# A change to a kernel

A Trainium2 kernel in raw Bass. Each change is traced through the code before it is run; then its result is given, and at the end why.

## The inputs

From the reference program:

~~~python
kernel_name = 'mk_vit_tower_cls_d2_tok_img768_r4_a4e19a'
~~~

The reference program's inputs, by name, type and shape:

~~~text
x: float32 [16, 3, 128, 128]
cls_tok: float32 [1, 1, 192]
L0_tok_ln1_g: float32 [768]
L0_tok_ln1_b: float32 [768]
L0_tok_W: float32 [768, 192]
L0_tok_b: float32 [192]
L0_tok_ln2_g: float32 [192]
L0_tok_ln2_b: float32 [192]
L0_attn_Wq: float32 [192, 192]
L0_attn_Wk: float32 [192, 192]
L0_attn_Wv: float32 [192, 192]
L0_attn_Wo: float32 [192, 192]
L0_ffn_attn_q: float32 [4, 192, 768]
L0_ffn_attn_k: float32 [4, 192, 768]
L0_ffn_attn_v: float32 [4, 192, 768]
L0_ffn_attn_o: float32 [4, 768, 192]
L0_ffn_ffn_wi: float32 [4, 192, 768]
L0_ffn_ffn_wo: float32 [4, 768, 192]
L0_ffn_ln1: float32 [4, 192]
L0_ffn_ln2: float32 [4, 192]
L0_ffn_ln_f: float32 [192]
L0_ffn_rel_emb: float32 [32, 12]
L0_ffn_gate_w: float32 [2, 192, 8]
L0_ffn_moe_w1: float32 [2, 8, 192, 768]
L0_ffn_moe_w2: float32 [2, 8, 768, 192]
L1_attn_sc_token: float32 [1, 196, 192]
L1_attn_W_qkv: float32 [192, 576]
L1_attn_W_proj: float32 [192, 192]
L1_attn_b_proj: float32 [192]
L1_ffn_w_fc_sh: float32 [192, 192]
L1_ffn_w_proj_sh: float32 [192, 192]
L1_ffn_w1: float32 [8, 192, 192]
L1_ffn_w2: float32 [8, 192, 192]
L1_ffn_router_w: float32 [8, 192]
L1_ffn_balance_bias: float32 [8]
~~~

## The kernel

This version passes the check below. Parts that the changes do not touch are left out, as marked.

~~~python
import numpy as np
import concourse.bass as bass
from concourse import mybir
from contextlib import ExitStack
F32 = mybir.dt.float32
U32 = mybir.dt.uint32
ALU = mybir.AluOpType
ACT = mybir.ActivationFunctionType
AX = mybir.AxisListType
ds = bass.ds
IMAGES, SIDE, PATCH, COLORS = 16, 8, 16, 3
D, DP = 192, 96
N = SIDE * SIDE + 1
GI = 4
G = IMAGES // GI
T = GI * N
HEADS, DH, DK = 12, 16, 64
F = 768
FC = F // 128
E = 8
SC = 196
SCH = SC // 2
HB = 6
NBUCKETS, MAX_DISTANCE = 32, 128
def bucket_one_hot():
    rel = np.arange(N - 1, -N, -1)
    nb, exact = NBUCKETS // 2, NBUCKETS // 4
    n = np.abs(rel)
    scale = np.float32(np.log(MAX_DISTANCE / exact))
    large = exact + (np.log(np.maximum(n, 1).astype(np.float32) / np.float32(exact)) / scale
                     * np.float32(nb - exact)).astype(np.int32)
    bucket = (rel > 0) * nb + np.where(n < exact, n, np.minimum(large, nb - 1))
    return (np.arange(NBUCKETS)[:, None] == bucket[None, :]).astype(np.float32)
class Count:
    LEAD = 4
    def __init__(self, sem, per):
        self.sem, self.per = sem, per
    def at(self, step, n):
        return (step + self.LEAD) * self.per + n
def vit_tower(nc, a, out):
    ctx = ExitStack()
    with ctx:
        def sb(name, shape, dt=F32):
            return ctx.enter_context(nc.sbuf_tensor(name, shape, dt))
        def ps(name, shape):
            return ctx.enter_context(nc.psum_tensor(name, shape, F32))
        counts = {}
        def count(name, engine, per=1):
            c = Count(ctx.enter_context(nc.semaphore(name)), per)
            counts.setdefault(engine, []).append(c)
            return c
        def sem(name):
            return ctx.enter_context(nc.semaphore(name))
# ... lines 54 to 70 left out
        kT = sb("kT", [128, FC, T])
        ctxT = qT
        v = sb("v", [N, GI, F])
        P = sb("P", [N, GI, HEADS * N])
        PT = sb("PT", [N, 2, HEADS * N])
        hid = sb("hid", [128, 2, FC, T])
# ... lines 77 to 79 left out
        biasq = sb("biasq", [N, HEADS * N])
        ident = sb("ident", [128, 128])
        ones = sb("ones", [DP, DP])
        eps5 = sb("eps5", [128, 1])
        eps6 = sb("eps6", [128, 1])
        onec = sb("onec", [128, 1])
        sel = sb("sel", [E, E, 128])
        cwT = sb("cwT", [E, T])
        mx = sb("mx", [N, GI, HEADS])
        sm = sb("sm", [N, GI, HEADS])
        lg = sb("lg", [N, GI, E])
        top = sb("top", [N, GI, E])
        idx = sb("idx", [N, GI, E], U32)
# ... lines 93 to 100 left out
        def part(p, *shape):
            n = int(np.prod(shape))
            x = moe[0:p, at[0]:at[0] + n]
            at[0] += n
            assert at[0] <= E * (2 * F + FC * D)
            names = "abcd"[:len(shape)]
            return x.rearrange(f"p ({' '.join(names)}) -> p {' '.join(names)}",
                               **dict(zip(names, shape))) if len(shape) > 1 else x
        X = part(128, COLORS * PATCH, SIDE * PATCH)
# ... lines 110 to 131 left out
        at[0] = 0
        lq = part(DP, 2, 3 * 128)
        lk = part(DP, 2, 3 * 128)
        lv = part(DP, 2, D)
        lp = part(DP, 2, D)
        scT = part(DP, 2, SC)
        ksc = part(128, 3, SC)
        vsc = part(SCH, 2, D)
        bpr = part(DP, 2)
        PL = part(N, 2, HEADS, N + SC)
        PTo = part(N, HEADS, N)
        PTs = part(SCH, HEADS, 2, N)
        m_up = wq, wk, wv, wi
        fup = part(DP, E + 1, 2, D)
        fdn = part(DP, E + 1, 2, D)
        rtr = part(DP, 2, E)
        q3 = qT[:, 0:3, :]
        k3 = kT[:, 0:3, :]
        va = v[:, :, 0:HEADS * (DH + 1)].rearrange("p i (h d) -> p i h d", h=HEADS)
        yc = kT[0:N, 3:5, 0:D]
        cT = xn2
        xg = xn1
        pq = ps("pq", [128, 4, 512])
        pa = [pq[:, 0, :], pq[:, 1, :]]
        pb = [pq[:, 2, :], pq[:, 3, :]]
        py = ps("py", [128, 2, 512])
        pn = ps("pn", [128, 512])
        pc = ps("pc", [128, 512])
        JOBS = [("q", j) for j in range(FC)] + [("k", j) for j in range(FC)]
        JOBS += [("v", i, s) for i in range(GI) for s in range(2)]
        JOBS += [("s", i, s) for i in range(GI) for s in range(2)]
        for i in range(GI):
            JOBS += [("pt", i, 0), ("pt", i, 1)]
            if i:
                JOBS += [("pv", i - 1)]
        JOBS += [("pv", GI - 1), ("o", 0), ("o", 1)]
        def place(h, starts):
            return h % starts * (HEADS // starts) + h // starts
        def by_dve(job):
            return job[0] in "so" or (job[0] == "pt" and job[2] == 1)
        NJ = len(JOBS)
        NJD = sum(by_dve(j) for j in JOBS)
        job_at = {j: k for k, j in enumerate(JOBS)}
        s_const = sem("s_const")
# ... lines 176 to 207 left out
        a_qkv = count("a_qkv", "scalar", 6 + GI)
# ... lines 209 to 213 left out
        a_ri = count("a_ri", "vector", GI)
        a_yn = count("a_yn", "vector", GI)
# ... lines 216 to 256 left out
        b_scv = sem("b_scv")
# ... lines 258 to 260 left out
        b_qkv = count("b_qkv", "scalar", 6 + GI)
# ... lines 262 to 268 left out
        b_yn = count("b_yn", "vector", GI)
        b_yt = count("b_yt", "tensor", GI)
        b_ct = count("b_ct", "scalar", GI)
# ... lines 272 to 287 left out
        def credits(eng, name):
            for c in counts.get(name, []):
                eng.sem_inc(c.sem, c.LEAD * c.per)
        def wait(eng, c, step, n):
            eng.wait_ge(c.sem, c.at(step, n))
        def grp(x, g):
            return x[:, :, ds(g * T, T)]
        def over(x, n):
            return x.unsqueeze(1).broadcast_to([x.shape[0], n, x.shape[1]])
        def norms_before1(t):
            return n_ms.at(0, 0) + (t * 2 - 1 if not (isinstance(t, int) and t == 0) else 0)
        def norms_before2(t):
            return n_ms.at(0, 0) + t * 2 + 2
# ... lines 301 to 344 left out
            def row(name, i):
                return a[name][ds(i, 1), :, :].rearrange("l (c p) n -> p (l c) n", c=2)
            def row128(name, i):
                return a[name][ds(i, 1), :, :].rearrange("l (j p) n -> p (l j) n", p=128)
# ... lines 349 to 383 left out
            for g in range(G):
                wait(sp, r_res, g, 1)
                for c in range(2):
                    sp.dma_start(out[c * DP:(c + 1) * DP, g * T:(g + 1) * T], hT[:, c, g * T:(g + 1) * T]).then_inc(s_out, 16)
            sp.wait_ge(s_out, 16 * 2 * G)
        TW = 16 * 14
        LW = 16 * (4 + 4 + 2 + 2 * E + 1)
        @block.gpsimd
        def _(pool):
            credits(pool, "gpsimd")
            for w in (tq, tk):
                pool.memset(w, 0.0).then_inc(s_const, 1)
            pool.memset(onec[:, :], 1.0).then_inc(s_const, 1)
            pool.memset(ones[:, :], 1.0 / D).then_inc(s_const, 1)
            pool.memset(eps5[:, :], 1e-5).then_inc(s_const, 1)
            pool.memset(eps6[:, :], 1e-6).then_inc(s_const, 1)
            pool.memset(ident[:, :], 0.0).then_inc(s_const, 1)
            pool.memset(sel[:, :, :], 0.0).then_inc(s_const, 1)
            pool.memset(tmask, 0.5).then_inc(s_const, 1)
            pool.memset(v[:, :, :], 1.0).then_inc(s_const, 1)
            pool.iota(iot[:, :, :], [[0, GI], [1, E]], base=0, channel_multiplier=0,
                      allow_small_or_imprecise_dtypes=True).then_inc(s_const, 1)
            pool.wait_ge(s_const, 11)
            pool.affine_select(out=ident[:, :], in_=ident[:, :], compare_op=ALU.not_equal, fill=1.0,
                               base=0, pattern=[[-1, 128]], channel_multiplier=1).then_inc(s_const, 1)
            pool.affine_select(out=sel[:, :, :], in_=sel[:, :, :], compare_op=ALU.not_equal, fill=1.0,
                               base=0, pattern=[[-1, E], [0, 128]], channel_multiplier=1).then_inc(s_const, 1)
            pool.affine_select(out=tmask, in_=tmask, compare_op=ALU.is_gt, fill=1.0,
                               base=0, pattern=[[-1, N]], channel_multiplier=1).then_inc(s_const, 1)
            def ln_block(k):
                with pool.Fori(0, G) as g:
                    wait(pool, l_xc, k * G + g, 1)
                    pool.tensor_tensor(sqg[:, :, :], xg[:, :, :], xg[:, :, :], ALU.mult).then_inc(l_sq.sem, 1)
            ln_block(0)
            ln_block(1)
            def n1(t):
                wait(pool, y_used, t - G, 1)
                pool.wait_ge(n_ms.sem, norms_before1(t))
                u = grp(uT, t % G)
                pool.tensor_tensor(sq1[:, :, :], u, u, ALU.mult).then_inc(n_sq.sem, 1)
            def a2(t, g):
                pass
            def a1n2(layer, t, tb, gb, kind):
                if tb is not None:
                    wait(pool, j_dve, tb, NJD)
                    pool.wait_ge(n_ms.sem, norms_before2(tb))
                    pool.tensor_tensor(sqg[:, :, :], grp(uT, gb), grp(uT, gb), ALU.mult).then_inc(n_sq.sem, 1)
                if t is not None and tb is not None:
                    n1(t + 1)
                if t is not None:
                    def norm(i):
                        wait(pool, p_inv, t, i + 1)
                        pi = P[:, i, :].rearrange("p (h k) -> p h k", h=HEADS)
                        pool.tensor_tensor(pi, pi, sm[:, i, :].unsqueeze(2).broadcast_to([N, HEADS, N]),
                                           ALU.mult).then_inc(p_nrm.sem, 1)
                    for i in range(GI):
                        wait(pool, p_max, t, i + 1)
# ... lines 441 to 446 left out
            def b(kind, pair, layer, t, m, g, ta):
                pass
            wait(pool, l_done, 2 * G - 1, 1)
            t5_layers(pool, n1, a2, a1n2, b)
            with pool.Fori(0, G) as g:
                wait(pool, y_used, 4 * G - 1, 1)
                wait(pool, f_ms, g - 1, 1)
                pool.tensor_tensor(sqg[:, :, :], grp(uT, g), grp(uT, g), ALU.mult).then_inc(f_sq.sem, 1)
            wait(pool, y_done, 4 * G - 1, 1)
            for w in (lq, lk):
# ... lines 457 to 459 left out
            with pool.Fori(0, G) as g:
                for e in range(E + 1):
                    hb = hid[0:DP, e % 2, 0:2, :]
                    h2 = hid[0:DP, e % 2, 2:4, :]
                    if e == 0:
                        wait(pool, r_act, g, 2)
                        wait(pool, r_dn, g - 1, E + 1)
                        pool.tensor_tensor(h2, hb, hb, ALU.mult).then_inc(r_sqr.sem, 1)
                    else:
                        wait(pool, r_mul, g, e)
                        pool.tensor_tensor(h2, hb, h2, ALU.mult).then_inc(r_sqr.sem, 1)
        @block.scalar
        def _(act):
            credits(act, "scalar")
            act.wait_ge(s_const, 14)
            act.wait_ge(t_st, SIDE)
            act.activation(rs1, mv1[:, :, 1], ACT.Sqrt, bias=eps5[:, :]).then_inc(t_sd, 1)
            act.wait_ge(s_tw, TW)
            with act.Fori(0, SIDE // 2) as it:
                for par in range(2):
                    w = it * 2 + par
# ... lines 481 to 488 left out
                    wait(act, t_ych, w, 3)
                    act.activation(rs2[:, par:par + 1], mv2[:, par, 1:2], ACT.Sqrt, bias=eps5[:, :]).then_inc(t_ysd.sem, 1)
            def ln_block(k):
                with act.Fori(0, G) as g:
                    wait(act, l_var, k * G + g, 1)
                    act.activation(rn[:, :], pn[0:DP, 0:T], ACT.Sqrt, bias=eps5[0:DP, :]).then_inc(l_sd.sem, 1)
            ln_block(0)
            with act.Fori(0, G) as g:
                for j in range(6):
                    wait(act, a_qk, g, j + 1)
                    if j == 0:
                        wait(act, a_s, g - 1, GI)
                    act.activation((q3 if j < 3 else k3)[:, j % 3, :], pa[j % 2][:, 0:T], ACT.Copy).then_inc(a_qkv.sem, 1)
                for i in range(GI):
                    wait(act, a_v, g, i + 1)
                    act.activation(va[:, i, :, 0:DH], pb[i % 2][0:N, 0:D].rearrange("p (h d) -> p h d", h=HEADS),
                                   ACT.Copy).then_inc(a_qkv.sem, 1)
                for i in range(GI):
                    wait(act, a_s, g, i + 1)
                    act.activation(P[:, i, :].rearrange("p (b x) -> p b x", b=4), pq[0:N, :, 0:3 * N], ACT.Square,
                                   scale=0.25, bias=onec[0:N, :]).then_inc(a_sqr.sem, 1)
                for i in range(GI):
                    wait(act, a_yt, g, i + 1)
                    act.activation(cT[:, :, i * N:(i + 1) * N], pc[0:DP, 0:2 * N].rearrange("p (c n) -> p c n", c=2),
                                   ACT.Copy).then_inc(a_ct.sem, 1)
            ln_block(1)
            def n1(t):
                act.wait_ge(n_ms.sem, norms_before1(t) + 1)
                act.activation(rn[:, :], pn[0:DP, 0:T], ACT.Sqrt, bias=eps6[0:DP, :]).then_inc(n_sd.sem, 1)
            def empty(t, job, dst, src, **kw):
                wait(act, j_full, t, job_at[job] + 1)
                act.activation(dst, src, ACT.Copy).then_inc(j_act.sem, 1)
            def a2(t, g):
                for k in range(job_at[("pt", 0, 0)], NJ):
                    job = JOBS[k]
                    if by_dve(job):
                        continue
                    i = job[1]
                    if job[0] == "pt":
                        empty(t, job, PT[:, i % 2, 0:HB * N], pa[k % 2][0:N, 0:HB * N])
                    else:
                        empty(t, job, ctxT[:, :, i * N:(i + 1) * N],
                              pa[k % 2][:, 0:HB * N].rearrange("p (j n) -> p j n", j=FC))
            def relus(t, ks, kind, m):
                for k in ks:
                    if k == 0:
                        wait(act, y_done, t - 1, 1)
                    wait(act, u_full[kind], m, k + 1)
                    act.activation(hid[:, 0, k, :], pb[k % 2][:, 0:T], ACT.Relu).then_inc(h_act[kind].sem, 1)
            def a1n2(layer, t, tb, gb, kind):
                if t is not None:
# ... lines 540 to 542 left out
                if tb is not None:
                    act.wait_ge(n_ms.sem, norms_before2(tb) + 1)
                    act.activation(rn[:, :], pn[0:DP, 0:T], ACT.Sqrt, bias=eps6[0:DP, :]).then_inc(n_sd.sem, 1)
                if t is not None:
                    for i in range(GI):
# ... lines 548 to 550 left out
            def b(kind, pair, layer, t, m, g, ta):
# ... lines 552 to 558 left out
                if kind == 1:
                    wait(act, g_ch, m, 7)
                    act.activation(gw[:, :, 1:2], gw[:, :, 0:1], ACT.Exp).then_inc(g_exp.sem, 1)
                    for e in range(1, E + 1):
                        if e >= 2:
                            wait(act, d_done, m, e - 1)
                        for k in range(FC):
                            wait(act, u_full[1], m, e * FC + k + 1)
                            act.activation(hid[:, e % 2, k, :], pb[k % 2][:, 0:T], ACT.Gelu).then_inc(h_act[1].sem, 1)
            def exp(t, i):
                wait(act, p_sub, t, i + 1)
                act.activation(P[:, i, :], P[:, i, :], ACT.Exp).then_inc(p_exp.sem, 1)
            def a1n2_first(layer, t, tb, gb, kind):
                a1n2(layer, t, tb, gb, kind)
                if tb is None:
                    for i in range(GI):
                        exp(t, i)
            t5_layers(act, n1, a2, a1n2_first, b)
            with act.Fori(0, G) as g:
                wait(act, f_ms, g, 1)
                wait(act, f_res, g - 1, 1)
                act.activation(rn[:, :], pn[0:DP, 0:T], ACT.Sqrt, bias=eps6[0:DP, :]).then_inc(f_sd.sem, 1)
            ln_block(2)
            for j in range(3):
                act.wait_ge(b_sc, j + 1)
                act.activation(ksc[:, j, :], pa[j % 2][:, 0:SC], ACT.Copy).then_inc(b_scv, 1)
            for j in range(2):
                act.wait_ge(b_sc, 4 + j)
                act.activation(vsc[:, j, :], pb[j % 2][0:SCH, 0:D], ACT.Copy).then_inc(b_scv, 1)
            with act.Fori(0, G) as g:
                for j in range(6):
                    wait(act, b_qk, g, j + 1)
                    act.activation((q3 if j < 3 else k3)[:, j % 3, :], pa[j % 2][:, 0:T], ACT.Copy,
                                   scale=DH ** -0.5 if j < 3 else 1.0).then_inc(b_qkv.sem, 1)
                for i in range(GI):
                    wait(act, b_v, g, i + 1)
                    act.activation(v[:, i, 0:D], pb[i % 2][0:N, 0:D], ACT.Copy).then_inc(b_qkv.sem, 1)
                def exps(i, s):
                    wait(act, b_mx, g, HB * i + s + 1)
                    if s == 0:
                        wait(act, b_pt, g, HB * max(0, i - 1))
                    for h in (2 * s, 2 * s + 1):
                        last = act.activation(PL[:, i % 2, h, :], pq[0:N, h % 4, 0:N + SC], ACT.Exp, bias=mx[:, i, h:h + 1],
                                              accum_out=sm[:, i, h:h + 1])
                    last.then_inc(b_ex.sem, 1)
                def empty_ct(i):
                    wait(act, b_yt, g, i + 1)
                    act.activation(cT[:, :, i * N:(i + 1) * N], pc[0:DP, 0:2 * N].rearrange("p (c n) -> p c n", c=2),
                                   ACT.Copy).then_inc(b_ct.sem, 1)
                for s in range(HB):
                    exps(0, s)
                for i in range(GI):
                    for s in range(HB):
                        if i + 1 < GI:
# ... lines 613 to 617 left out
            with act.Fori(0, G) as g:
                wait(act, r_log, g, 1)
                act.activation(lg[:, :, :].rearrange("p i e -> p (i e)"), pn[0:N, 0:GI * E], ACT.Sigmoid).then_inc(r_sig.sem, 1)
                for e in range(E + 1):
                    wait(act, r_sqr, g, e - 1) if e >= 2 else wait(act, r_sqr, g - 1, E + 1)
                    for k in range(2):
                        wait(act, r_up, g, 2 * e + k + 1)
                        act.activation(hid[0:DP, e % 2, k, :], pb[k][0:DP, 0:T], ACT.Relu).then_inc(r_act.sem, 1)
        @block.vector
        def _(dve):
            credits(dve, "vector")
            nlink = [0]
            def link(ins, c, step, fixed=False):
                nlink[0] += 1
                ins.then_inc(c.sem, 1)
                wait(dve, c, step, nlink[0])
                if fixed:
                    dve.sem_inc(s_held, 1)
# ... lines 636 to 643 left out
            dve.wait_ge(t_sd, 1)
            dve.reciprocal(rs1, rs1).then_inc(t_rs, 1)
            dve.wait_ge(t_rs, 1)
            dve.wait_ge(s_tw, TW)
            with dve.Fori(0, SIDE // 2) as it:
                for par in range(2):
                    w = it * 2 + par
                    wait(dve, t_tr, w - 2, 2)
                    dve.tensor_scalar(xnt[:, par, :].rearrange("p (r q) -> p r q", q=PATCH),
                                      X[:, :, ds(w * PATCH, PATCH)],
                                      mv1[:, ds(w, 1), 0:1].rearrange("p a b -> p (a b)"), rs1[:, ds(w, 1)],
                                      ALU.subtract, ALU.mult).then_inc(t_xn.sem, 1)
                    nlink[0] = 0
                    wait(dve, t_y, w, 1)
# ... lines 658 to 662 left out
                    dve.tensor_scalar(ynt[:, par, :], ytk[:, par, :], mv2[:, par, 0:1], rs2[:, par:par + 1],
                                      ALU.subtract, ALU.mult).then_inc(t_yn.sem, 1)
                    wait(dve, t_yt, w, 1)
                    for c in range(2):
# ... lines 667 to 683 left out
            def ln_block(k):
                with dve.Fori(0, G) as g:
                    s = k * G + g
                    wait(dve, l_mean, s, 1)
                    wait(dve, l_done, s - 1, 1)
                    dve.tensor_tensor(xg[:, :, :], grp(hT, g), over(pn[0:DP, 0:T], 2), ALU.subtract).then_inc(l_xc.sem, 1)
                    wait(dve, l_sd, s, 1)
                    dve.reciprocal(rn[:, :], rn[:, :]).then_inc(l_inv.sem, 1)
                    wait(dve, l_inv, s, 1)
                    dve.tensor_tensor(grp(uT, g), xg[:, :, :], over(rn[:, :], 2), ALU.mult).then_inc(l_done.sem, 1)
            dve.wait_ge(t_cls, 1)
            ln_block(0)
            dve.wait_ge(s_const, 14)
            with dve.Fori(0, G) as g:
                wait(dve, a_v, g - 1, GI)
                wait(dve, l_done, G - 1, 1)
                dve.tensor_copy(xg[:, :, :], grp(uT, g)).then_inc(a_xg.sem, 1)
                for i in range(GI):
                    wait(dve, a_sqr, g, i + 1)
                    p = P[:, i, :].rearrange("p (h n) -> p h n", h=HEADS)
                    dve.scalar_tensor_tensor(p, p, 1.0, over(tmask, HEADS), ALU.add, ALU.mult).then_inc(a_a.sem, 1)
                for i in range(GI):
                    wait(dve, a_y, g, i + 1)
                    y = pb[i % 2][0:N, 0:HEADS * (DH + 1)].rearrange("p (h d) -> p h d", h=HEADS)
                    r = sm[:, i, :]
                    dve.reciprocal(r.unsqueeze(2), y[:, :, DH:DH + 1]).then_inc(a_ri.sem, 1)
                    wait(dve, a_ri, g, i + 1)
                    if i >= 2:
                        wait(dve, a_yt, g, i - 1)
                    dve.tensor_tensor(yc[:, i % 2, :].rearrange("p (h d) -> p h d", h=HEADS), y[:, :, 0:DH],
                                      r.unsqueeze(2).broadcast_to([N, HEADS, DH]), ALU.mult).then_inc(a_yn.sem, 1)
                wait(dve, a_o, g, 1)
                dve.tensor_tensor(grp(hT, g), grp(hT, g), py[0:DP, :, 0:T], ALU.add).then_inc(a_res.sem, 1)
            wait(dve, a_res, G - 1, 1)
            ln_block(1)
            def norm(dst, which, g, layer, nth, signal):
                dve.wait_ge(n_sd.sem, nth)
                dve.reciprocal(rn[:, :], rn[:, :]).then_inc(n_inv.sem, 1)
                dve.wait_ge(n_inv.sem, nth)
                for c in range(2):
                    last = dve.scalar_tensor_tensor(dst[:, c, :], uT[:, c, ds(g * T, T)],
                                                    lnw[:, ds(layer, 1), which, c],
                                                    rn[:, :], ALU.mult, ALU.mult)
                last.then_inc(signal.sem, 1)
            def n1(t):
                wait(dve, j_full, t - 1, job_at[("v", GI - 1, 1)] + 1)
                norm(xn1, 0, t % G, t // G, norms_before1(t) + 1, n_x1)
            def a2(t, g):
                for i in range(GI):
                    k = job_at[("pt", i, 1)]
                    wait(dve, j_full, t, k + 1)
                    dve.tensor_copy(PT[:, i % 2, HB * N:], pa[k % 2][0:N, 0:HB * N]).then_inc(j_dve.sem, 1)
                for c in range(2):
                    k = job_at[("o", c)]
                    wait(dve, j_full, t, k + 1)
                    u = uT[:, c, ds(g * T, T)]
                    dve.tensor_tensor(u, u, pa[k % 2][0:DP, 0:T], ALU.add).then_inc(j_dve.sem, 1)
            def a1n2(layer, t, tb, gb, kind):
                if tb is not None:
# ... lines 743 to 745 left out
                if t is not None:
                    def total(i):
                        wait(dve, p_exp, t, i + 1)
                        dve.reduce_sum(sm[:, i, :], P[:, i, :].rearrange("p (h k) -> p h k", h=HEADS), AX.X).then_inc(p_sum.sem, 1)
                        wait(dve, p_sum, t, i + 1)
                        dve.reciprocal(sm[:, i, :], sm[:, i, :]).then_inc(p_inv.sem, 1)
                    wait(dve, j_full, t - 1, NJ)
                    for i in range(GI):
# ... lines 754 to 790 left out
            def top2(link, src):
                for i in range(GI):
                    last = dve.max(top[:, i, :], src[:, i, :])
                link(last, fixed=True)
                for i in range(GI):
                    last = dve.max_index(idx[:, i, :], top[:, i, :], src[:, i, :])
                link(last)
                link(dve.tensor_copy(idf[:, :, :], idx[:, :, :]))
                link(dve.tensor_tensor(m1[:, :, :], iot[:, :, :], idf[:, :, 0:1].broadcast_to([N, GI, E]), ALU.is_equal))
                link(dve.tensor_tensor(m2[:, :, :], iot[:, :, :], idf[:, :, 1:2].broadcast_to([N, GI, E]), ALU.is_equal))
# ... lines 801 to 815 left out
            with dve.Fori(0, G) as g:
# ... lines 817 to 819 left out
                def maxima(i, s):
                    wait(dve, b_s, g, HB * i + s + 1)
                    b = 2 * (s % 2)
                    dve.tensor_reduce(mx[:, i, 2 * s:2 * s + 2], pq[0:N, b:b + 2, 0:N + SC], AX.X, ALU.max,
                                      negate=True).then_inc(b_mx.sem, 1)
                for s in range(HB):
                    maxima(0, s)
                for i in range(GI):
                    wait(dve, b_y, g, i)
                    for s in range(HB):
# ... lines 830 to 835 left out
                        else:
                            src, dst = py[0:N, s % 2, 0:HB * N], PTo[:, HB * (s - 4):HB * (s - 3), :]
                            dst = dst.rearrange("p h n -> p (h n)")
                        dve.tensor_copy(dst, src).then_inc(b_pe.sem, 1)
                    wait(dve, b_ex, g, HB * (i + 1))
                    dve.reciprocal(sm[:, i, :], sm[:, i, :]).then_inc(b_ri.sem, 1)
                    wait(dve, b_ri, g, i + 1)
                    wait(dve, b_y, g, i + 1)
                    wait(dve, b_yt, g, max(0, i - 1))
                    dve.tensor_tensor(yc[:, i % 2, :].rearrange("p (h d) -> p h d", h=HEADS),
                                      pn[0:N, 0:D].rearrange("p (h d) -> p h d", h=HEADS),
                                      sm[:, i, :].unsqueeze(2).broadcast_to([N, HEADS, DH]), ALU.mult).then_inc(b_yn.sem, 1)
                wait(dve, b_o, g, 1)
                for c in range(2):
                    h = hT[:, c, ds(g * T, T)]
                    dve.scalar_tensor_tensor(h, py[0:DP, c, 0:T], bpr[:, c:c + 1], h, ALU.add, ALU.add).then_inc(b_res.sem, 1)
            wait(dve, b_res, G - 1, 2)
            ln_block(3)
            with dve.Fori(0, G) as g:
# ... lines 855 to 867 left out
                assert nlink[0] == r_ch.per, nlink
                dve.tensor_tensor(cw[:, :, :], m1[:, :, :], gw[:, :, 1:2].broadcast_to([N, GI, E]), ALU.mult).then_inc(r_cw.sem, 1)
                wait(dve, r_cwt, g, 1)
                dve.tensor_copy(cwT[:, :], pn[0:E, 0:T]).then_inc(r_cws.sem, 1)
                for e in range(1, E + 1):
                    hb = hid[0:DP, e % 2, 0:2, :]
# ... lines 874 to 876 left out
                    if e >= 2:
                        wait(dve, r_dn, g, e - 1)
                    dve.tensor_tensor(h2, hb, over(pc[0:DP, 0:T], 2), ALU.mult).then_inc(r_mul.sem, 1)
                wait(dve, r_dn, g, E + 1)
                dve.tensor_tensor(grp(hT, g), grp(hT, g), py[0:DP, :, 0:T], ALU.add).then_inc(r_res.sem, 1)
        @block.tensor
        def _(pe):
            credits(pe, "tensor")
            def mm2(dst, lhs, rhs):
                for c in range(2):
                    last = pe.matmul(dst, lhs(c), rhs(c), start=c == 0, stop=c == 1)
                return last
            pe.wait_ge(s_const, 14)
            pe.wait_ge(s_tw, TW)
            with pe.Fori(0, SIDE // 2) as it:
                for par in range(2):
                    w = it * 2 + par
                    wait(pe, t_xn, w, 1)
                    for half in range(2):
# ... lines 896 to 917 left out
            def ln_block(k):
                with pe.Fori(0, G) as g:
                    s = k * G + g
                    wait(pe, l_sd, s - 1, 1)
                    mm2(pn[0:DP, 0:T], lambda c: ones[:, :], lambda c: hT[:, c, ds(g * T, T)]).then_inc(l_mean.sem, 1)
                    wait(pe, l_sq, s, 1)
                    mm2(pn[0:DP, 0:T], lambda c: ones[:, :], lambda c: sqg[:, c, :]).then_inc(l_var.sem, 1)
            pe.wait_ge(t_cls, 1)
            ln_block(0)
            pe.wait_ge(s_aw, 16 * 6)
            pe.wait_ge(t_bev, 4)
            with pe.Fori(0, G) as g:
                wait(pe, a_xg, g, 1)
                for j in range(6):
                    if j < 2:
                        wait(pe, a_sqr, g - 1, GI)
                    else:
                        wait(pe, a_qkv, g, j - 1)
                    w = tq if j < 3 else tk
                    mm2(pa[j % 2][:, 0:T], lambda c: w[:, c, (j % 3) * 128:(j % 3 + 1) * 128],
                        lambda c: xg[:, c, :]).then_inc(a_qk.sem, 1)
                for i in range(GI):
                    if i < 2:
                        wait(pe, a_yn, g - 1, GI)
                    else:
                        wait(pe, a_qkv, g, 6 + i - 1)
                    mm2(pb[i % 2][0:N, 0:D], lambda c: xg[:, c, i * N:(i + 1) * N], lambda c: tv[:, c, :]).then_inc(a_v.sem, 1)
                wait(pe, a_qkv, g, 6 + GI)
                for i in range(GI):
                    wait(pe, a_sqr, g, i)
                    for h in range(HEADS):
                        r = 32 * (h % 4)
                        last = pe.matmul(pq[0:N, h % 4, h // 4 * N:(h // 4 + 1) * N],
                                         k3[r:r + DH, h // 4, i * N:(i + 1) * N],
                                         q3[r:r + DH, h // 4, i * N:(i + 1) * N], start=True, stop=True)
                    last.then_inc(a_s.sem, 1)
                wait(pe, a_sqr, g, GI)
                for i in range(GI):
                    wait(pe, a_a, g, i + 1)
                    if i >= 2:
                        wait(pe, a_yn, g, i - 1)
                    for h in range(HEADS):
                        last = pe.matmul(pb[i % 2][0:N, h * (DH + 1):(h + 1) * (DH + 1)], P[:, i, place(h, 4) * N:(place(h, 4) + 1) * N],
                                         va[:, i, h, :], start=True, stop=True)
                    last.then_inc(a_y.sem, 1)
                for i in range(GI):
                    wait(pe, a_yn, g, i + 1)
                    wait(pe, a_ct, g, i)
                    for c in range(2):
                        last = pe.transpose(pc[0:DP, c * N:(c + 1) * N], yc[:, i % 2, c * DP:(c + 1) * DP], ident[0:N, 0:N])
# ... lines 968 to 975 left out
            def n1(t):
                pe.wait_ge(n_sq.sem, norms_before1(t) + 1)
                pe.wait_ge(n_sd.sem, norms_before1(t))
                mm2(pn[0:DP, 0:T], lambda c: ones[:, :], lambda c: sq1[:, c, :]).then_inc(n_ms.sem, 1)
            def bank_free(t, k):
                step, kk = (t, k - 2) if k >= 2 else (t - 1, NJ + k - 2)
                mine = by_dve(JOBS[kk])
                n = sum(by_dve(j) == mine for j in JOBS[:kk + 1])
                wait(pe, j_dve if mine else j_act, step, n)
            def a2(t, g):
                for k in range(job_at[("pt", 0, 0)], NJ):
# ... lines 987 to 1031 left out
            def scores(t, i):
                wait(pe, j_act, t, 2 * FC)
                for s in range(2):
                    k = job_at[("s", i, s)]
                    bank_free(t, k)
                    for hh in range(HB):
                        h = 2 * hh + s
                        r = DK * s
                        last = pe.matmul(pa[k % 2][0:N, hh * N:(hh + 1) * N],
                                         qT[r:r + DK, h // 2, i * N:(i + 1) * N],
                                         kT[r:r + DK, h // 2, i * N:(i + 1) * N], start=True, stop=True)
                    last.then_inc(j_full.sem, 1)
            def b(kind, pair, layer, t, m, g, ta):
# ... lines 1045 to 1058 left out
                def down(e, experts):
                    w = wf[:, :, :] if e == 0 else w2[:, e - 1]
                    for o in range(2):
                        for k in range(FC):
                            last = pe.matmul(py[0:DP, o, 0:T], w[:, k, o * DP:(o + 1) * DP], hid[:, e % 2, k, :],
                                             start=e == 0 and k == 0, stop=e == experts and k == FC - 1)
                    return last
# ... lines 1066 to 1088 left out
                for e in range(1, E + 1):
                    pe.matmul(pc[:, 0:T], sel[:, e - 1, :], cwT[:, :], start=True, stop=True).then_inc(c_full.sem, 1)
                    if e < E:
                        up(e + 1)
                    wait(pe, h_mul, m, 2 * e)
                    last = down(e, E)
                    last.then_inc((d_done if e < E else y_done).sem, 1)
            wait(pe, l_sd, 2 * G - 1, 1)
            t5_layers(pe, n1, a2, a1n2, b)
            with pe.Fori(0, G) as g:
                wait(pe, f_sq, g, 1)
                wait(pe, f_sd, g - 1, 1)
                mm2(pn[0:DP, 0:T], lambda c: ones[:, :], lambda c: sqg[:, c, :]).then_inc(f_ms.sem, 1)
            wait(pe, f_res, G - 1, 1)
            wait(pe, f_sd, G - 1, 1)
            ln_block(2)
            pe.wait_ge(s_lw, LW)
            for j in range(3):
                if j == 2:
                    pe.wait_ge(b_scv, 1)
                mm2(pa[j % 2][:, 0:SC], lambda c: lk[:, c, j * 128:(j + 1) * 128], lambda c: scT[:, c, :]).then_inc(b_sc, 1)
            for j in range(2):
                mm2(pb[j][0:SCH, 0:D], lambda c: scT[:, c, j * SCH:(j + 1) * SCH], lambda c: lv[:, c, :]).then_inc(b_sc, 1)
            pe.wait_ge(b_scv, 5)
            with pe.Fori(0, G) as g:
                wait(pe, b_xg, g, 1)
                for j in range(6):
                    if j < 2:
                        wait(pe, b_ex, g - 1, HB * GI)
                    else:
                        wait(pe, b_qkv, g, j - 1)
                    w = lq if j < 3 else lk
                    mm2(pa[j % 2][:, 0:T], lambda c: w[:, c, (j % 3) * 128:(j % 3 + 1) * 128],
                        lambda c: xg[:, c, :]).then_inc(b_qk.sem, 1)
                for i in range(GI):
                    if i >= 2:
                        wait(pe, b_qkv, g, 6 + i - 1)
                    mm2(pb[i % 2][0:N, 0:D], lambda c: xg[:, c, i * N:(i + 1) * N], lambda c: lv[:, c, :]).then_inc(b_v.sem, 1)
                wait(pe, b_qkv, g, 6 + GI)
                def two_scores(i, s):
                    if HB * i + s >= 2:
                        wait(pe, b_ex, g, HB * i + s - 1)
                    for h in (2 * s, 2 * s + 1):
                        r = 32 * (h % 4)
                        q = q3[r:r + DH, h // 4, i * N:(i + 1) * N]
                        pe.matmul(pq[0:N, h % 4, 0:N], q, k3[r:r + DH, h // 4, i * N:(i + 1) * N], start=True, stop=True)
                        last = pe.matmul(pq[0:N, h % 4, N:N + SC], q, ksc[r:r + DH, h // 4, :], start=True, stop=True)
                    last.then_inc(b_s.sem, 1)
                def transpose_ctx(i):
                    wait(pe, b_yn, g, i + 1)
                    wait(pe, b_ct, g, i)
                    for c in range(2):
                        last = pe.transpose(pc[0:DP, c * N:(c + 1) * N], yc[:, i % 2, c * DP:(c + 1) * DP], ident[0:N, 0:N])
                    last.then_inc(b_yt.sem, 1)
                for s in range(HB):
                    two_scores(0, s)
                for i in range(GI):
                    for s in range(HB):
                        if i + 1 < GI:
# ... lines 1148 to 1160 left out
                        else:
                            for k in range(HB):
                                last = pe.transpose(py[0:N, s % 2, k * N:(k + 1) * N], PL[:, i % 2, HB * (s - 4) + k, 0:N], ident[0:N, 0:N])
                        last.then_inc(b_pt.sem, 1)
                    wait(pe, b_pe, g, HB * (i + 1))
                    wait(pe, b_yn, g, i)
                    for h in range(HEADS):
                        dst = pn[0:N, h * DH:(h + 1) * DH]
                        pe.matmul(dst, PTo[:, h, :], v[:, i, h * DH:(h + 1) * DH], start=True, stop=False)
                        for j in range(2):
                            last = pe.matmul(dst, PTs[:, h, j, :], vsc[:, j, h * DH:(h + 1) * DH], start=False, stop=j == 1)
                    last.then_inc(b_y.sem, 1)
                transpose_ctx(GI - 1)
                wait(pe, b_ct, g, GI)
                for o in range(2):
                    last = mm2(py[0:DP, o, 0:T], lambda c: lp[:, c, o * DP:(o + 1) * DP], lambda c: cT[:, c, :])
                last.then_inc(b_o.sem, 1)
# ... lines 1178 to 1180 left out
            with pe.Fori(0, G) as g:
# ... lines 1182 to 1186 left out
                def up(e):
                    for k in range(2):
                        if e:
                            wait(pe, r_act, g, 2 * e + k - 1)
                        mm2(pb[k][0:DP, 0:T], lambda c: fup[:, e, c, k * DP:(k + 1) * DP],
                            lambda c: xg[:, c, :]).then_inc(r_up.sem, 1)
                def down(e):
                    for o in range(2):
                        for c in range(2):
                            last = pe.matmul(py[0:DP, o, 0:T], fdn[:, e, c, o * DP:(o + 1) * DP], hid[0:DP, e % 2, 2 + c, :],
                                             start=e == 0 and c == 0, stop=e == E and c == 1)
                    last.then_inc(r_dn.sem, 1)
# ... lines 1199 to 1208 left out
                for e in range(1, E + 1):
                    if e == 1:
                        wait(pe, r_mul, g - 1, E)
                    pe.matmul(pc[:, 0:T], sel[:, e - 1, :], cwT[:, :], start=True, stop=True).then_inc(r_c.sem, 1)
                    if e < E:
                        up(e + 1)
                    wait(pe, r_sqr, g, e + 1)
                    down(e)
_AS_THEY_ARE = [
# ... lines 1218 to 1222 left out
def kernel(**inputs):
# ... lines 1224 to 1242 left out
    a = {n[3:]: nc.dram_tensor(n, x.shape, _mybir.dt.from_np(x.dtype), kind="ExternalInput").ap()
         for n, x in arrays.items()}
    out = nc.dram_tensor("out_T", (D, IMAGES * N), F32, kind="ExternalOutput").ap()
# ... lines 1246 to 1249 left out
~~~

## The check

Each version is built for the chip and then run in the instruction-level simulator with its race detector on. The run must end, and the outputs must be finite and agree with the reference within bounds. A version can fail by a data race, a semaphore race, a deadlock, NaN or inf, wrong values, a read of memory that it has not written, or a refusal by the build. The simulator fills memory that was never written with NaN and refuses most reads of bytes that still belong to an earlier tile.

## Change 1, to the kernel above

~~~diff
--- before.py
+++ after.py
@@ -83,6 +83,7 @@
         eps5 = sb("eps5", [128, 1])
         eps6 = sb("eps6", [128, 1])
         onec = sb("onec", [128, 1])
+        parity = sb("parity", [128, 2])
         sel = sb("sel", [E, E, 128])
         cwT = sb("cwT", [E, T])
         mx = sb("mx", [N, GI, HEADS])
@@ -135,7 +136,7 @@
         lv = part(DP, 2, D)
         lp = part(DP, 2, D)
         scT = part(DP, 2, SC)
-        ksc = part(128, 3, SC)
+        ksc = part(128, 2, 3, SC)
         vsc = part(SCH, 2, D)
         bpr = part(DP, 2)
         PL = part(N, 2, HEADS, N + SC)
@@ -146,8 +147,8 @@
         fdn = part(DP, E + 1, 2, D)
         rtr = part(DP, 2, E)
         q3 = qT[:, 0:3, :]
-        k3 = kT[:, 0:3, :]
-        va = v[:, :, 0:HEADS * (DH + 1)].rearrange("p i (h d) -> p i h d", h=HEADS)
+        kz = hid[:, :, 0:3, :]
+        va = v[:, :, 0:4 * 64].rearrange("p i (a x) -> p i a x", a=4)
         yc = kT[0:N, 3:5, 0:D]
         cT = xn2
         xg = xn1
@@ -155,8 +156,11 @@
         pa = [pq[:, 0, :], pq[:, 1, :]]
         pb = [pq[:, 2, :], pq[:, 3, :]]
         py = ps("py", [128, 2, 512])
-        pn = ps("pn", [128, 512])
-        pc = ps("pc", [128, 512])
+        pnc = ps("pnc", [128, 2, 512])
+        pn, pc = pnc[:, 0, :], pnc[:, 1, :]
+        pv_taylor = [pq[0:N, 2 * b:2 * b + 2, :].rearrange("p b x -> p (b x)") for b in range(2)]
+        pv_shared = pnc[0:N, :, :].rearrange("p b x -> p (b x)")
+        ctx_at = 256
         JOBS = [("q", j) for j in range(FC)] + [("k", j) for j in range(FC)]
         JOBS += [("v", i, s) for i in range(GI) for s in range(2)]
         JOBS += [("s", i, s) for i in range(GI) for s in range(2)]
@@ -387,6 +391,7 @@
                     sp.dma_start(out[c * DP:(c + 1) * DP, g * T:(g + 1) * T], hT[:, c, g * T:(g + 1) * T]).then_inc(s_out, 16)
             sp.wait_ge(s_out, 16 * 2 * G)
         TW = 16 * 14
+        CONSTS = 19
         LW = 16 * (4 + 4 + 2 + 2 * E + 1)
         @block.gpsimd
         def _(pool):
@@ -394,6 +399,7 @@
             for w in (tq, tk):
                 pool.memset(w, 0.0).then_inc(s_const, 1)
             pool.memset(onec[:, :], 1.0).then_inc(s_const, 1)
+            pool.memset(parity[:, :], 0.0).then_inc(s_const, 1)
             pool.memset(ones[:, :], 1.0 / D).then_inc(s_const, 1)
             pool.memset(eps5[:, :], 1e-5).then_inc(s_const, 1)
             pool.memset(eps6[:, :], 1e-6).then_inc(s_const, 1)
@@ -403,7 +409,10 @@
             pool.memset(v[:, :, :], 1.0).then_inc(s_const, 1)
             pool.iota(iot[:, :, :], [[0, GI], [1, E]], base=0, channel_multiplier=0,
                       allow_small_or_imprecise_dtypes=True).then_inc(s_const, 1)
-            pool.wait_ge(s_const, 11)
+            pool.wait_ge(s_const, 12)
+            for slot in range(4):
+                pool.memset(parity[32 * slot:32 * slot + 32, slot % 2:slot % 2 + 1], 1.0).then_inc(s_const, 1)
+            pool.wait_ge(s_const, 16)
             pool.affine_select(out=ident[:, :], in_=ident[:, :], compare_op=ALU.not_equal, fill=1.0,
                                base=0, pattern=[[-1, 128]], channel_multiplier=1).then_inc(s_const, 1)
             pool.affine_select(out=sel[:, :, :], in_=sel[:, :, :], compare_op=ALU.not_equal, fill=1.0,
@@ -471,7 +480,7 @@
         @block.scalar
         def _(act):
             credits(act, "scalar")
-            act.wait_ge(s_const, 14)
+            act.wait_ge(s_const, CONSTS)
             act.wait_ge(t_st, SIDE)
             act.activation(rs1, mv1[:, :, 1], ACT.Sqrt, bias=eps5[:, :]).then_inc(t_sd, 1)
             act.wait_ge(s_tw, TW)
@@ -498,10 +507,15 @@
                     wait(act, a_qk, g, j + 1)
                     if j == 0:
                         wait(act, a_s, g - 1, GI)
-                    act.activation((q3 if j < 3 else k3)[:, j % 3, :], pa[j % 2][:, 0:T], ACT.Copy).then_inc(a_qkv.sem, 1)
+                    if j < 3:
+                        last = act.activation(q3[:, j, :], pa[j % 2][:, 0:T], ACT.Copy)
+                    else:
+                        for par in range(2):
+                            last = act.activation(kz[:, par, j - 3, :], pa[j % 2][:, 0:T], ACT.Copy, scale=parity[:, par:par + 1])
+                    last.then_inc(a_qkv.sem, 1)
                 for i in range(GI):
                     wait(act, a_v, g, i + 1)
-                    act.activation(va[:, i, :, 0:DH], pb[i % 2][0:N, 0:D].rearrange("p (h d) -> p h d", h=HEADS),
+                    act.activation(va[:, i, :, 0:3 * DH], pb[i % 2][0:N, 0:D].rearrange("p (a x) -> p a x", a=4),
                                    ACT.Copy).then_inc(a_qkv.sem, 1)
                 for i in range(GI):
                     wait(act, a_s, g, i + 1)
@@ -581,15 +595,21 @@
             ln_block(2)
             for j in range(3):
                 act.wait_ge(b_sc, j + 1)
-                act.activation(ksc[:, j, :], pa[j % 2][:, 0:SC], ACT.Copy).then_inc(b_scv, 1)
+                for par in range(2):
+                    last = act.activation(ksc[:, par, j, :], pa[j % 2][:, 0:SC], ACT.Copy, scale=parity[:, par:par + 1])
+                last.then_inc(b_scv, 1)
             for j in range(2):
                 act.wait_ge(b_sc, 4 + j)
                 act.activation(vsc[:, j, :], pb[j % 2][0:SCH, 0:D], ACT.Copy).then_inc(b_scv, 1)
             with act.Fori(0, G) as g:
                 for j in range(6):
                     wait(act, b_qk, g, j + 1)
-                    act.activation((q3 if j < 3 else k3)[:, j % 3, :], pa[j % 2][:, 0:T], ACT.Copy,
-                                   scale=DH ** -0.5 if j < 3 else 1.0).then_inc(b_qkv.sem, 1)
+                    if j < 3:
+                        last = act.activation(q3[:, j, :], pa[j % 2][:, 0:T], ACT.Copy, scale=DH ** -0.5)
+                    else:
+                        for par in range(2):
+                            last = act.activation(kz[:, par, j - 3, :], pa[j % 2][:, 0:T], ACT.Copy, scale=parity[:, par:par + 1])
+                    last.then_inc(b_qkv.sem, 1)
                 for i in range(GI):
                     wait(act, b_v, g, i + 1)
                     act.activation(v[:, i, 0:D], pb[i % 2][0:N, 0:D], ACT.Copy).then_inc(b_qkv.sem, 1)
@@ -603,7 +623,7 @@
                     last.then_inc(b_ex.sem, 1)
                 def empty_ct(i):
                     wait(act, b_yt, g, i + 1)
-                    act.activation(cT[:, :, i * N:(i + 1) * N], pc[0:DP, 0:2 * N].rearrange("p (c n) -> p c n", c=2),
+                    act.activation(cT[:, :, i * N:(i + 1) * N], pc[0:DP, ctx_at:ctx_at + 2 * N].rearrange("p (c n) -> p c n", c=2),
                                    ACT.Copy).then_inc(b_ct.sem, 1)
                 for s in range(HB):
                     exps(0, s)
@@ -691,9 +711,16 @@
                     dve.reciprocal(rn[:, :], rn[:, :]).then_inc(l_inv.sem, 1)
                     wait(dve, l_inv, s, 1)
                     dve.tensor_tensor(grp(uT, g), xg[:, :, :], over(rn[:, :], 2), ALU.mult).then_inc(l_done.sem, 1)
+            def own_heads(i, y, n):
+                for a0 in range(0, HEADS, n):
+                    last = dve.tensor_tensor(
+                        yc[:, i % 2, a0 * DH:(a0 + n) * DH].rearrange("p (h d) -> p h d", h=n),
+                        y[:, a0 * 64:a0 * 64 + n * (64 + DH)].rearrange("p (h x) -> p h x", x=64 + DH)[:, :, 0:DH],
+                        sm[:, i, a0:a0 + n].unsqueeze(2).broadcast_to([N, n, DH]), ALU.mult)
+                return last
             dve.wait_ge(t_cls, 1)
             ln_block(0)
-            dve.wait_ge(s_const, 14)
+            dve.wait_ge(s_const, CONSTS)
             with dve.Fori(0, G) as g:
                 wait(dve, a_v, g - 1, GI)
                 wait(dve, l_done, G - 1, 1)
@@ -704,14 +731,14 @@
                     dve.scalar_tensor_tensor(p, p, 1.0, over(tmask, HEADS), ALU.add, ALU.mult).then_inc(a_a.sem, 1)
                 for i in range(GI):
                     wait(dve, a_y, g, i + 1)
-                    y = pb[i % 2][0:N, 0:HEADS * (DH + 1)].rearrange("p (h d) -> p h d", h=HEADS)
+                    y = pv_taylor[i % 2]
                     r = sm[:, i, :]
-                    dve.reciprocal(r.unsqueeze(2), y[:, :, DH:DH + 1]).then_inc(a_ri.sem, 1)
+                    dve.reciprocal(r.unsqueeze(2), y[:, 0:HEADS * 64].rearrange("p (h x) -> p h x", x=64)[:, :, 3 * DH:3 * DH + 1]
+                                   ).then_inc(a_ri.sem, 1)
                     wait(dve, a_ri, g, i + 1)
                     if i >= 2:
                         wait(dve, a_yt, g, i - 1)
-                    dve.tensor_tensor(yc[:, i % 2, :].rearrange("p (h d) -> p h d", h=HEADS), y[:, :, 0:DH],
-                                      r.unsqueeze(2).broadcast_to([N, HEADS, DH]), ALU.mult).then_inc(a_yn.sem, 1)
+                    own_heads(i, y, 3).then_inc(a_yn.sem, 1)
                 wait(dve, a_o, g, 1)
                 dve.tensor_tensor(grp(hT, g), grp(hT, g), py[0:DP, :, 0:T], ALU.add).then_inc(a_res.sem, 1)
             wait(dve, a_res, G - 1, 1)
@@ -842,9 +869,7 @@
                     wait(dve, b_ri, g, i + 1)
                     wait(dve, b_y, g, i + 1)
                     wait(dve, b_yt, g, max(0, i - 1))
-                    dve.tensor_tensor(yc[:, i % 2, :].rearrange("p (h d) -> p h d", h=HEADS),
-                                      pn[0:N, 0:D].rearrange("p (h d) -> p h d", h=HEADS),
-                                      sm[:, i, :].unsqueeze(2).broadcast_to([N, HEADS, DH]), ALU.mult).then_inc(b_yn.sem, 1)
+                    own_heads(i, pv_shared, 4).then_inc(b_yn.sem, 1)
                 wait(dve, b_o, g, 1)
                 for c in range(2):
                     h = hT[:, c, ds(g * T, T)]
@@ -886,7 +911,7 @@
                 for c in range(2):
                     last = pe.matmul(dst, lhs(c), rhs(c), start=c == 0, stop=c == 1)
                 return last
-            pe.wait_ge(s_const, 14)
+            pe.wait_ge(s_const, CONSTS)
             pe.wait_ge(s_tw, TW)
             with pe.Fori(0, SIDE // 2) as it:
                 for par in range(2):
@@ -946,10 +971,10 @@
                 for i in range(GI):
                     wait(pe, a_sqr, g, i)
                     for h in range(HEADS):
-                        r = 32 * (h % 4)
+                        r = 64 * (h % 4 // 2)
                         last = pe.matmul(pq[0:N, h % 4, h // 4 * N:(h // 4 + 1) * N],
-                                         k3[r:r + DH, h // 4, i * N:(i + 1) * N],
-                                         q3[r:r + DH, h // 4, i * N:(i + 1) * N], start=True, stop=True)
+                                         kz[r:r + 64, h % 2, h // 4, i * N:(i + 1) * N],
+                                         q3[r:r + 64, h // 4, i * N:(i + 1) * N], start=True, stop=True)
                     last.then_inc(a_s.sem, 1)
                 wait(pe, a_sqr, g, GI)
                 for i in range(GI):
@@ -957,8 +982,8 @@
                     if i >= 2:
                         wait(pe, a_yn, g, i - 1)
                     for h in range(HEADS):
-                        last = pe.matmul(pb[i % 2][0:N, h * (DH + 1):(h + 1) * (DH + 1)], P[:, i, place(h, 4) * N:(place(h, 4) + 1) * N],
-                                         va[:, i, h, :], start=True, stop=True)
+                        last = pe.matmul(pv_taylor[i % 2][:, h * 64:(h + 1) * 64], P[:, i, place(h, 4) * N:(place(h, 4) + 1) * N],
+                                         va[:, i, h // 3, :], start=True, stop=True)
                     last.then_inc(a_y.sem, 1)
                 for i in range(GI):
                     wait(pe, a_yn, g, i + 1)
@@ -1129,16 +1154,16 @@
                     if HB * i + s >= 2:
                         wait(pe, b_ex, g, HB * i + s - 1)
                     for h in (2 * s, 2 * s + 1):
-                        r = 32 * (h % 4)
-                        q = q3[r:r + DH, h // 4, i * N:(i + 1) * N]
-                        pe.matmul(pq[0:N, h % 4, 0:N], q, k3[r:r + DH, h // 4, i * N:(i + 1) * N], start=True, stop=True)
-                        last = pe.matmul(pq[0:N, h % 4, N:N + SC], q, ksc[r:r + DH, h // 4, :], start=True, stop=True)
+                        r = 64 * (h % 4 // 2)
+                        q = q3[r:r + 64, h // 4, i * N:(i + 1) * N]
+                        pe.matmul(pq[0:N, h % 4, 0:N], q, kz[r:r + 64, h % 2, h // 4, i * N:(i + 1) * N], start=True, stop=True)
+                        last = pe.matmul(pq[0:N, h % 4, N:N + SC], q, ksc[r:r + 64, h % 2, h // 4, :], start=True, stop=True)
                     last.then_inc(b_s.sem, 1)
                 def transpose_ctx(i):
                     wait(pe, b_yn, g, i + 1)
                     wait(pe, b_ct, g, i)
                     for c in range(2):
-                        last = pe.transpose(pc[0:DP, c * N:(c + 1) * N], yc[:, i % 2, c * DP:(c + 1) * DP], ident[0:N, 0:N])
+                        last = pe.transpose(pc[0:DP, ctx_at + c * N:ctx_at + (c + 1) * N], yc[:, i % 2, c * DP:(c + 1) * DP], ident[0:N, 0:N])
                     last.then_inc(b_yt.sem, 1)
                 for s in range(HB):
                     two_scores(0, s)
@@ -1165,10 +1190,11 @@
                     wait(pe, b_pe, g, HB * (i + 1))
                     wait(pe, b_yn, g, i)
                     for h in range(HEADS):
-                        dst = pn[0:N, h * DH:(h + 1) * DH]
-                        pe.matmul(dst, PTo[:, h, :], v[:, i, h * DH:(h + 1) * DH], start=True, stop=False)
+                        dst = pv_shared[:, h * 64:(h + 1) * 64]
+                        four = slice(h // 4 * 64, h // 4 * 64 + 64)
+                        pe.matmul(dst, PTo[:, h, :], v[:, i, four], start=True, stop=False)
                         for j in range(2):
-                            last = pe.matmul(dst, PTs[:, h, j, :], vsc[:, j, h * DH:(h + 1) * DH], start=False, stop=j == 1)
+                            last = pe.matmul(dst, PTs[:, h, j, :], vsc[:, j, four], start=False, stop=j == 1)
                     last.then_inc(b_y.sem, 1)
                 transpose_ctx(GI - 1)
                 wait(pe, b_ct, g, GI)
~~~

### Trace

1. Hunks in order.
- New SBUF `parity` [128, 2].
- `ksc` doubles to (128, 2, 3, SC) in `moe`.
- `k3` (in `kT`) becomes `kz` (in `hid`); `va` becomes 4 groups of 64 columns of `v`.
- `pn`, `pc` merge into `pnc`; new views `pv_taylor[b]` (pq banks 2b, 2b+1), `pv_shared` (both pnc banks), `ctx_at = 256`.
- `CONSTS = 19`; five memsets on `s_const`, waits 12 and 16.
- ScalarE: k copies twice with `scale=parity`; `va` copy; `ksc` twice; `empty_ct` reads pc 256:386.
- VectorE: `own_heads`; reciprocal from `pv_taylor`.
- TensorE: score contraction 64 rows; PV outputs 64 wide in both phases; `transpose_ctx` writes pc 256:386.

2. `s_const`. First batch: tq, tk, onec, parity, ones, eps5, eps6, ident, sel, tmask, v, iota = 12, matching the wait. Four parity memsets give 16, three `affine_select` give 19 = `CONSTS`. The wait at 12 orders the zero fill before the ones. Counts agree.

3. Space. `moe` row: 8·(1536+1152) = 21504 elements. Parts: 768+768+384+384+392+1176+384+2+6264+780+1560+3456+3456+16 = 19790, under the assert. PSUM: 4+2+2 = 8 banks. `parity` adds 8 bytes per partition; the SBUF total cannot be formed from the printed lines.

4. Score values. Head h sits at rows 32·(h%4). `parity[:,0]` is 1 on slots 0 and 2, `parity[:,1]` on 1 and 3. h=0: r=0, par 0 keeps slot 0. h=1: r=0, slot 1. h=2: r=64, slot 2. h=3: r=64, slot 3. Padding rows 16:32 of a slot must be zero: `tq`, `tk` are memset to 0; the body for `lq`, `lk` is left out. All 128 partitions of `q3` and `kz` are written. Heads 0,1 (row tile 0) go to banks 0,1 and heads 2,3 (row tile 64) to banks 2,3, so no bank has two row tiles.

5. Is `Copy` with a pointer `scale` legal? The Trainium skill, "ScalarE activation tables: per-element evaluation and per-set limits", allows scale as a per-partition SBUF pointer but notes special compiler operand handling for Copy. Whether the builder refuses it is not decided by the printed lines; it stays a small risk.

6. `kz` in `hid`. Phase a precedes any other use of `hid`; the k writes of group g follow `wait(act, a_s, g - 1, GI)`. In phase b, the k write follows `b_qk`, whose j=0 waited `b_ex` (g−1, 24), after all scores of g−1. Readers of `kz` wait `a_qkv`/`b_qkv` at 10. Ordered.

7. PV values, phase a. `va` group a holds heads 3a..3a+2 in columns 0:48; columns 48:64 keep the memset 1.0, so column 48 is the denominator. `own_heads` with a0=9, n=3 reads 576+80·hh: 576, 656, 736, i.e. head 9+hh at offset 16·hh, end 816 ≤ 1024. Each 64-wide output lies within a bank, since 512/64 = 8.

8. Banks, phase a. Old PV outputs used `pb[i % 2]`, banks 2 and 3. New: i=0,2 use banks 0,1; i=1,3 use banks 2,3 (768 columns: all of the first bank, 256 of the second). Within a group: `wait(pe, a_sqr, g, GI)` frees pq before PV, and `wait(pe, a_yn, g, i - 1)` frees the pair for i=2,3.

9. Across groups: is `pa` (banks 0,1) free when group g+1 starts? The j<2 projections wait only `a_xg` (g+1) and `a_sqr` (g, 4). The last new readers of banks 0,1 are VectorE's reciprocal and `own_heads` for i=2 of group g, signalled by `a_yn` count 3. TensorE itself, earlier in group g, runs `wait(pe, a_yn, g, i + 1)` before each transpose, up to i=3, so it has seen count 4 before reaching group g+1. `a_yn` rides on the last of the four `tensor_tensor`; the PSUM page gives the VectorE queue as strict FIFO. Banks 0–3 are released. This closes. After the last group the same wait covers later users.

10. Phase a transposes still write `pc[0:DP, c*N:...]` and nothing new touches pc there.

11. Phase b values. Group of four heads: `four` = 64 columns of `v`, head h at offset 16·(h%4). `own_heads` n=4, a0=8: 512+80·hh → 512, 592, 672, 752..768; slice end 832. Each group of three matmuls completes before the next `start=True`, so cleared bits harm nothing. Columns 512:768 of `pv_shared` are pc 0:256; transposes use pc 256:386. Bytes are disjoint, but the bank is shared.

12. Who touches the pc bank in phase b? TensorE PV(i) heads 8..11 (partitions 0:65), TensorE `transpose_ctx` (0:96), VectorE `own_heads` a0=8 (0:65), ScalarE `empty_ct` (0:96). Before the change only the transposes and `empty_ct` did. The Trainium skill, "PSUM — Partial Sum Buffer", states that two engines on one bank and quadrant collide even at disjoint columns, read against read included.

13. PV(i) against `empty_ct(i−1)`. PV(i) waits `b_pe` (g, 6(i+1)) and `b_yn` (g, i); no `b_ct` wait is printed before it. The call of `transpose_ctx(i−1)` inside the loop is in lines 1148–1160, left out, as is the place of `empty_ct` on ScalarE (613–617). The trailing `transpose_ctx(GI - 1)` puts the other calls inside the s loop, ahead of PV(i). `transpose_ctx(i−1)` waits `b_ct` only to count i−1, covering `empty_ct(i−2)`. So `empty_ct(i−1)`, released by `b_yt` count i, has no direct edge to PV(i).

14. Indirect edges? `b_pe` comes from VectorE, which waits on `b_s`, `b_pt` (TensorE) and `b_ex`. For i=1, `wait(dve, b_ex, g, 12)` comes after the `b_pe` copies of i=1; those before them reach count 6. TensorE's `two_scores(i+1, s)` waits `b_ex` up to 6(i+1)+4, which would cover `empty_ct(i−1)` only if ScalarE issues it before that exp; that position is unseen. For i=3 there are no further scores: the highest `b_ex` needed is 24, the exps of image 3, issued in ScalarE's iteration 2. `empty_ct(2)` needs `b_yt` 3, after `b_yn` 3, after PV(2), which TensorE issues after `two_scores(3, 5)`. An edge exists only if ScalarE places `empty_ct(2)` before the final exps of image 3; with `transpose_ctx(2)` in TensorE's iteration 3, the matching place is ScalarE's iteration 3, after them.

15. The same holds for VectorE `own_heads(3)`: it waits `b_ri`, `b_y` 4, `b_yt` 2, `b_ex` 24, none of them `b_ct`. Its pc read is unordered with `empty_ct(2)` by any printed line.

16. Weighing. Counts, PSUM space and phase a close on quoted lines. The change makes the pc bank a PV target without adding a `b_ct` wait, so in the first group PV(3) writes and `own_heads(3)` reads that bank with nothing printed ordering them against ScalarE's `empty_ct(2)`. The overlap is by bank, not by bytes, so detection rests on the bank check. A build refusal of the pointer-scaled Copy would come earlier but is not shown. Forecast: a PSUM bank conflict in phase b.

Verdict before the run: it fails with a data race (chance of passing: 42 in 100).

### Result

The version failed with a data race.

~~~text
PsumBankConflict: PSUM bank conflict (core 0): PE WRITE(pnc) and the earlier Activation READ(pnc) both use PSUM bank 7, partitions 0-31, and nothing orders them: the earlier instruction is Activation instruction #1262 and engine PE is only synchronized with Activation instructions through #1261.
Prior Instruction I-2317 : ACT Activation wait:S[b_yt]>=R[Activation_tmp_2178] out=[dt.float32@xn2_set+130:[[520, 96], [260, 2], [1, 65]]] in=[dt.float32@pnc_set+768:[[1024, 96], [1, 130]], 0, 1, 0] func=ActivationFunctionType.Copy  update:S[b_ct]++1
Current Instruction I-8114 :  PE Matmult out=[dt.float32@pnc_set+512:[[1024, 65], [1, 64]]] in=[dt.float32@v_set+2432:[[3072, 65], [1, 64]], dt.float32@moe_set+11042:[[21504, 65], [1, 65]]] start_tensor_calc=True stop_tensor_calc=False tile_size=(128, 128) tile_position=(0, 0) 
~~~

## Trying a fix

Steps 13 and 14 found it. The Activation's `xn2_set+130` is `empty_ct(2)`; the PE output `pnc_set+512`, with `v_set+2432` = 3·768+128, is PV(3), head 8, in bank 7. TensorE must wait for `b_ct` count i before PV(i); `b_y` then also orders `own_heads(i)`.

~~~diff
--- before.py
+++ after.py
@@ -1190,4 +1190,5 @@
                     wait(pe, b_pe, g, HB * (i + 1))
                     wait(pe, b_yn, g, i)
+                    wait(pe, b_ct, g, i)
                     for h in range(HEADS):
                         dst = pv_shared[:, h * 64:(h + 1) * 64]
~~~

The wait puts PV(i) after `empty_ct(i - 1)`; for i=0 the count is already met by the previous group or the credits. `own_heads(i)` follows through `b_y`. The new risk is a deadlock if ScalarE reaches `empty_ct(i - 1)` only after something that needs PV(i); the left-out lines likely place it in iteration i, where no printed wait of the exps needs PV(i). A later fault in the groups not yet run stays possible. Chance of passing: 86 in 100.

The patched version passed the check.

The pass confirms that the `b_ct` wait removes the reported conflict and that the guess about the left-out lines, no deadlock, held; the patched version was not run on a chip. It cures the fault and keeps the whole change. It gives up a possible overlap: heads 0 to 7 of PV(3), which write the `pn` bank, now also wait for `empty_ct(2)`. The check reported no other fault.

## Why change 1 failed

The rule is in the Trainium skill, "PSUM — Partial Sum Buffer": two engines in one bank and quadrant at the same time collide even at disjoint columns. Before the change PV wrote the `pn` bank alone, so the `b_ct` wait in `transpose_ctx` was enough to guard `pc`.

On a chip an overlap raises `PSUM_COLLISION` and the read can return wrong data; whether the timing overlaps there is not run.

The trace in hindsight. The forecast was right. Steps 12 to 14 decided it; step 14 left open where `empty_ct(2)` stands in the left-out lines, and the message bears out the placing that it thought likely.

Step 15 holds too. Its pair, `own_heads(3)` against `empty_ct(2)`, is ordered in the patched version through `b_y` count 4.

Step 5's doubt is settled for the build, which accepted the pointer-scaled `Copy`. The pass of the patched version in the simulator also settles step 3's SBUF total and shows no wrong value from step 4's unseen `lq`, `lk` padding.

To carry over. When a matmul output is widened into a PSUM bank that another engine already uses, list every read and write by other engines in that bank and the quadrants the output touches, not only in its columns. Check that the new matmul and the new reads of its output are ordered with each of them, by a direct wait or through other waits, including on the last loop trip, where indirect waits can run out.
